# A change to a kernel

A Trainium2 kernel in Tile for eight cores. Each change is traced through the code before it is run; then its result is given, and at the end why.

## The inputs

From the reference program:

~~~python
kernel_name = 'mk_adaln_d2_jaxref_r8_2eeb36'
~~~

The reference program's inputs, by name, type and shape, before any split over the cores:

~~~text
L0_attn_x: bfloat16 [16, 512, 128]
L0_attn_Wq: bfloat16 [128, 512]
L0_attn_Wk: bfloat16 [128, 512]
L0_attn_Wv: bfloat16 [128, 512]
L0_attn_Wout: bfloat16 [512, 128]
L0_attn_bout: bfloat16 [128]
L0_ffn_w_gate: bfloat16 [128, 8]
L0_ffn_w_expert: bfloat16 [128, 128]
L0_ffn_b_expert: bfloat16 [128]
L0_c: bfloat16 [16, 128]
L0_wmod: bfloat16 [128, 768]
L1_attn_Wq: bfloat16 [128, 128]
L1_attn_Wk: bfloat16 [128, 128]
L1_attn_Wv: bfloat16 [128, 128]
L1_attn_bias_table: bfloat16 [255, 16]
L1_attn_ln_gamma: bfloat16 [128]
L1_attn_ln_beta: bfloat16 [128]
L1_ffn_w_router: bfloat16 [128, 8]
L1_ffn_w_gating: bfloat16 [128, 8]
L1_ffn_w_gate: bfloat16 [8, 128, 512]
L1_ffn_w_up: bfloat16 [8, 128, 512]
L1_ffn_w_down: bfloat16 [8, 512, 128]
L1_c: bfloat16 [16, 128]
L1_wmod: bfloat16 [128, 768]
~~~

## The kernel

This version passes the check below.

~~~python
from contextlib import ExitStack
import numpy as np
import ml_dtypes
import concourse.bass as bass
import concourse.tile as tile
from concourse import mybir
F32 = mybir.dt.float32
BF = mybir.dt.bfloat16
AF = mybir.ActivationFunctionType
OP = mybir.AluOpType
AX = mybir.AxisListType
GROUP = [list(range(8))]
FORCE = 0.0
def input_shard_spec():
    return {}
def _consts():
    ident = np.eye(128, dtype=np.float32)
    ustrict = np.triu(np.ones((128, 128), np.float32), 1)
    ones = np.ones((128, 128), np.float32)
    e0 = np.zeros((128, 128), np.float32)
    e0[0, :] = 1.0
    anti = ident[::-1].copy()
    return np.concatenate([ident, ustrict, ones, e0, anti], axis=1).astype(ml_dtypes.bfloat16)
def _consts32():
    out = np.zeros((128, 16), np.float32)
    for p in range(128):
        out[p, (p // 8) % 4] = 1.0
    out[:, 4:12] = 8.0 - np.arange(8)[None, :]
    out[:, 12:16] = -0.5
    return out
def cols(k):
    return slice(256 * (k // 2) + k % 2, 256 * (k // 2) + 256, 2)
def chain(*gens):
    for g in gens:
        yield from g
def merge(main, *sides, drain=True):
    live = [list(x) + [None] * (3 - len(x)) for x in sides]
    def turn():
        for x in list(live):
            for _ in range(x[1]):
                r = next(x[0], END)
                if r is END:
                    if x[2] is None:
                        live.remove(x)
                        break
                    x[0], x[2] = x[2], None
                elif r is IDLE and x[2] is not None:
                    if next(x[2], END) is END:
                        x[2] = None
    for _ in main:
        turn()
    while live and drain:
        turn()
IDLE, END = "idle", "end"
def slow(g):
    for _ in g:
        yield
        yield
def wait(n):
    for _ in range(n):
        yield IDLE
class Kern:
    safe = False
    def __init__(self, tc, ins, out):
        self.tc, self.nc, self.ins, self.out = tc, tc.nc, ins, out
    def sb(self, shape, dt, name, pool=None):
        return (pool or self.sp).tile(shape, dt, name=name)
    def tmp(self, shape, dt, tag, bufs=1):
        return self.wp.tile(shape, dt, name=tag, tag=tag, bufs=bufs)
    def dn(self, name):
        return name + "_safe" if self.safe else name
    def b4(self):
        return self.wp.tile([128, 2080], BF, name="b4", tag="b4", bufs=9)
    def mm(self, shape, dt=F32):
        return self.pp.tile(shape, dt, name="mm", tag="mm", bufs=self.nmm)
    def st(self, shape=(128, 2, 512), dt=F32):
        return self.pp.tile(list(shape), dt, name="st", tag="st", bufs=self.nst)
    def dma(self, out, in_, eng=None):
        return (eng or self.nc.sync).dma_start(out=out, in_=in_)
    def setup(self):
        nc, ins, v, g = self.nc, self.ins, self.nc.vector, self.nc.gpsimd
        sb, dma = self.sb, self.dma
        self.mhalf = sb([128, 4], F32, "mhalf")
        g.memset(self.mhalf[:], -0.5)
        warm = self.b4()[:, 0:512]
        v.memset(warm, 0.0)
        wps = self.mm([128, 512])
        for _ in range(12):
            nc.tensor.matmul(wps[:], lhsT=warm[:, 0:128], rhs=warm, start=True, stop=True)
        nc.scalar.preload_act_table_set("exp_and_others")
        cw = nc.inline_tensor(_consts(), name=self.dn("cst_bf"))
        cst = sb([128, 640], BF, "cst")
        dma(cst[:], cw[:, :], nc.scalar)
        self.ident, self.ustrict, self.ones, self.e0, self.anti = (cst[:, i * 128:(i + 1) * 128] for i in range(5))
        self.wmod = [sb([128, 768], BF, f"wmod{l}") for l in range(2)]
        dma(self.wmod[0][:, 0:256], ins["L0_wmod"][:, 0:256], nc.scalar)
        pid = self.pid = nc.sync.partition_id()
        self.x0 = []
        def loadx(s):
            x0 = sb([128, 4, 128], BF, f"x0_{s}")
            src = ins["L0_attn_x"][:, :, :][bass.ds(pid + 8 * s, 1), :, :]
            dma(x0[:].rearrange("p (kk j) d -> p kk (j d)", j=2), src.rearrange("o (kk p j) d -> (o p) kk (j d)", kk=2, j=2))
            self.x0.append(x0)
        def load(name, shape, src, eng=None):
            t = sb(shape, BF, name)
            dma(t[:], src, eng)
            return t
        loadx(0)
        cc = sb([128, 4], BF, "cc")
        for l in range(2):
            src = ins[f"L{l}_c"][:, :].rearrange("(s r) d -> r d s", s=2)[bass.ds(pid, 1), :, :]
            dma(cc[:, 2 * l:2 * l + 2], src.rearrange("o d s -> (o d) s"))
        self.wq = load("wq", [128, 512], ins["L0_attn_Wq"][:, :], nc.scalar)
        self.wk = load("wk", [128, 512], ins["L0_attn_Wk"][:, :], nc.scalar)
        self.wv = load("wv", [128, 512], ins["L0_attn_Wv"][:, :])
        loadx(1)
        dma(self.wmod[0][:, 256:768], ins["L0_wmod"][:, 256:768])
        dma(self.wmod[1][:], ins["L1_wmod"][:, :])
        cw32 = nc.inline_tensor(_consts32(), name=self.dn("cst_f32"))
        c32 = sb([128, 16], F32, "c32")
        dma(c32[:], cw32[:, :])
        self.hmask = c32[:, 0:4]
        self.erank = c32[:, 4:12]
        rm = nc.inline_tensor(np.tril(np.ones((8, 8), np.float32), -1).reshape(8, 1, 8), name=self.dn("rmask_t"))
        self.rmask = sb([128, 8], F32, "rmask")
        dma(self.rmask[:], rm[:, :, :][bass.ds(pid, 1), :, :].rearrange("o a r -> (o a) r").to_broadcast([128, 8]))
        self.wout = load("wout", [128, 4, 128], ins["L0_attn_Wout"][:, :].rearrange("(c p) d -> p c d", p=128))
        self.wg0 = load("wg0", [128, 8], ins["L0_ffn_w_gate"][:, :])
        self.we0 = load("we0", [128, 128], ins["L0_ffn_w_expert"][:, :])
        def loadrow(name, n=128):
            t = sb([128, n], BF, name + "_r")
            dma(t[:], ins[name][:].unsqueeze(0).to_broadcast([128, n]))
            return t
        self.bout = loadrow("L0_attn_bout")
        self.be0 = loadrow("L0_ffn_b_expert")
        self.w1 = {n: load(f"w1{n}", [128, 128], ins[f"L1_attn_W{n}"][:, :]) for n in "qkv"}
        tab = self.tab = sb([128, 2, 16], BF, "tab")
        g.memset(tab[:], 0.0)
        bt = ins["L1_attn_bias_table"]
        dma(tab[:, 0, :], bt[0:128, :])
        dma(tab[0:127, 1, :], bt[128:255, :])
        self.gam = loadrow("L1_attn_ln_gamma")
        self.bet = loadrow("L1_attn_ln_beta")
        wr = sb([128, 16], BF, "wr")
        dma(wr[:, 0:8], ins["L1_ffn_w_router"][:, :])
        dma(wr[:, 8:16], ins["L1_ffn_w_gating"][:, :])
        self.wr = wr
        self.tbrow = sb([128, 16], BF, "tbrow")
        dma(self.tbrow[:], bt[254:255, :].to_broadcast([128, 16]))
        e1 = sb([128, 4], F32, "sc_e")
        nc.scalar.activation(e1[:], cc[:], AF.Exp, scale=-1.0)
        v.tensor_scalar(e1[:], e1[:], 1.0, None, OP.add)
        v.reciprocal(e1[:], e1[:])
        self.sc = sb([128, 4], BF, "sc")
        v.tensor_tensor(self.sc[:], cc[:], e1[:], OP.mult)
        self.modP = [sb([128, 6, 2], F32, f"modP{l}") for l in range(2)]
        self.modcols(0, 0, 2)
        self.vaug0 = []
        for s in range(2):
            t = self.b4()[:].rearrange("p (c h d) -> p c h d", c=4, h=8)
            g.memset(t[:, :, :, 64:65], 1.0)
            self.vaug0.append(t)
    def modcols(self, l, a, b):
        nc, v = self.nc, self.nc.vector
        ps = self.mm([128, 6, 2])
        for i in range(a, b):
            nc.tensor.matmul(ps[:, i, :], lhsT=self.wmod[l][:, i * 128:(i + 1) * 128], rhs=self.sc[:, 2 * l:2 * l + 2], start=True, stop=True)
        m = self.modP[l]
        v.tensor_copy(m[:, a:b, :], ps[:, a:b, :])
        for i in (1, 4):
            if a <= i < b:
                v.tensor_scalar(m[:, i, :], m[:, i, :], 1.0, None, OP.add)
    def gates(self, s):
        nc, v, g, sb, sc = self.nc, self.nc.vector, self.nc.gpsimd, self.sb, self.sc
        ps = self.mm([128, 3, 128])
        for i, (l, idx) in enumerate(((0, 2), (0, 5), (1, 2))):
            nc.tensor.matmul(ps[:, i, :], lhsT=sc[:, 2 * l + s:2 * l + s + 1].to_broadcast([128, 128]), rhs=self.wmod[l][:, idx * 128:(idx + 1) * 128], start=True, stop=True)
        raw = self.tmp([128, 3, 128], F32, "gBr")
        v.tensor_copy(raw[:], ps[:])
        yield
        gB = self.tmp([128, 3, 128], F32, "gB", 2)
        self.clamp(gB[:], raw[:], [128, 3, 128], "gBt")
        yield
        wo = sb([128, 4, 128], BF, f"woutG{s}")
        g.tensor_tensor(wo[:], self.wout[:], gB[:, 0, :].unsqueeze(1).to_broadcast([128, 4, 128]), OP.mult)
        b0 = self.tmp([128, 128], BF, "bias0")
        g.tensor_tensor(b0[:], self.bout[:], gB[:, 0, :], OP.mult)
        x0b = sb([128, 4, 128], F32, f"x0b{s}")
        g.tensor_tensor(x0b[:], self.x0[s][:], b0[:].unsqueeze(1).to_broadcast([128, 4, 128]), OP.add)
        yield
        we = sb([128, 128], BF, f"weG{s}")
        g.tensor_tensor(we[:], self.we0[:], gB[:, 1, :], OP.mult)
        b1 = sb([128, 128], BF, f"bias1{s}")
        g.tensor_tensor(b1[:], self.be0[:], gB[:, 1, :], OP.mult)
        yield
        gg = sb([128, 128], F32, f"gg{s}")
        g.tensor_tensor(gg[:], self.gam[:], gB[:, 2, :], OP.mult)
        gbt = sb([128, 128], F32, f"gbt{s}")
        g.tensor_tensor(gbt[:], self.bet[:], gB[:, 2, :], OP.mult)
        self.woutG.append(wo)
        self.x0b.append(x0b)
        self.weG.append(we)
        self.bias1.append(b1)
        self.gg.append(gg)
        self.gbeta.append(gbt)
        yield
    def setup2(self):
        self.woutG, self.weG, self.x0b, self.bias1, self.gg, self.gbeta = [], [], [], [], [], []
        self.modcols(0, 2, 6)
        yield
        yield from self.gates(0)
    def setup3(self):
        nc, ins, v, g = self.nc, self.ins, self.nc.vector, self.nc.gpsimd
        sb, dma, sc = self.sb, self.dma, self.sc
        self.modcols(1, 0, 6)
        yield
        self.vaug1, self.vb = [], []
        for s in range(2):
            t = sb([128, 4, 16, 32], BF, f"vaug1_{s}")
            g.memset(t[:], 0.0)
            g.memset(t[:, :, :, 8:9], 1.0)
            self.vaug1.append(t)
            t = sb([128, 2, 16, 32], BF, f"vb_{s}")
            g.memset(t[:], 0.0)
            self.vb.append(t)
        self.w1T = {}
        for n in "qkv":
            ps = self.mm([128, 128], BF)
            nc.tensor.transpose(ps[:], self.w1[n][:], self.ident)
            t = sb([128, 128], BF, f"w1T{n}")
            if n == "v":
                v.tensor_copy(t[:].rearrange("p (s b d) -> p s b d", s=4, b=4), ps[:].rearrange("p (b s d) -> p s b d", s=4, b=4))
            else:
                v.tensor_copy(t[:], ps[:])
            self.w1T[n] = t
            yield
        yield from self.gates(1)
        self.gbP = sb([128, 2], F32, "gbP")
        self.clamp(self.gbP[:], self.modP[1][:, 5, :], [128, 2], "gbPt")
        ps = self.mm([16, 2, 128], BF)
        for i in range(2):
            nc.tensor.transpose(ps[:, i, :], self.tab[:, i, :], self.ident)
        ext = sb([16, 512], BF, "ext")
        g.memset(ext[:], 0.0)
        t254 = sb([16, 1], F32, "t254")
        v.tensor_copy(t254[:], ps[:, 1, 126:127])
        v.tensor_scalar(ext[:, 0:255], ps[:].rearrange("h a b -> h (a b)")[:, 0:255], t254[:], None, OP.subtract)
        extd = nc.dram_tensor(self.dn("extd"), [16, 512], BF)
        dma(extd[:, :], ext[:])
        TB = sb([128, 16, 384], BF, "TB")
        ed = extd[:, :]
        dma(TB[:], bass.AP(ed.tensor, 0, [[1, 128], [512, 16], [1, 384]]))
        self.TB = TB
        t254p = sb([128, 4, 4, 8], BF, "t254p")
        g.tensor_copy(t254p[:], self.tbrow[:].rearrange("p (b s) -> p s b", s=4).unsqueeze(3).to_broadcast([128, 4, 4, 8]))
        self.t254p = t254p
        yield
    def clamp(self, out, in_, shape, name):
        v = self.nc.vector
        a = self.tmp(shape, F32, name + "a")
        b = self.tmp(shape, F32, name + "b")
        v.tensor_scalar(a[:], in_, 0.0, 2.0, OP.is_ge, OP.mult)
        v.scalar_tensor_tensor(b[:], in_, -1.0, in_, OP.mult, OP.max)
        v.tensor_scalar(b[:], b[:], 0.25, None, OP.max)
        v.scalar_tensor_tensor(out, a[:], -1.0, b[:], OP.add, OP.mult)
    def load_late(self, after):
        ins = self.ins
        E = mybir.EngineType
        for name, shape, src in (
            ("wg", [128, 8, 512], ins["L1_ffn_w_gate"][:, :, :].rearrange("e h f -> h e f")),
            ("wu", [128, 8, 512], ins["L1_ffn_w_up"][:, :, :].rearrange("e h f -> h e f")),
            ("wd", [128, 8, 4, 128], ins["L1_ffn_w_down"][:, :, :].rearrange("e (c p) h -> p e c h", p=128)),
        ):
            t = self.sb(shape, BF, name)
            d = self.dma(t[:], src)
            self.after(d, after)
            setattr(self, name, t)
    def after(self, a, b):
        self.tc.add_manual_dep(a.ins, b.ins.name, mybir.DependencyInfo(mybir.DependencyClass.NoSync, mybir.DependencyReason.DATA), reason="order")
    def stats(self, xt, mv, rs, z, name, first=None):
        nc, v, g = self.nc, self.nc.vector, self.nc.gpsimd
        st = self.sb([128, 2, 6], F32, f"{name}_st{z}")
        ks = slice(2 * z, 2 * z + 2)
        for k in range(2):
            i = v.bn_stats(st[:, k, :], xt[:, 2 * z + k, :])
            if first is not None:
                self.after(i, first)
        for k in range(2):
            v.bn_aggr(mv[:, 2 * z + k, :], st[:, k, :])
        g.tensor_scalar(rs[:, ks], mv[:, ks, 1], 1e-5, None, OP.add)
        g.tensor_tensor(rs[:, ks], rs[:, ks], self.mhalf[:, 0:2], OP.pow)
    def ln_mod_T(self, xt, l, s, which, name, first=None, lat=4, on_act=False):
        nc, v = self.nc, self.nc.vector
        mv = self.sb([128, 4, 2], F32, name + "_mv")
        rs = self.sb([128, 4], F32, name + "_rs")
        xn = self.tmp([128, 4, 128], BF, "xn", 2)
        for z in range(2):
            self.stats(xt, mv, rs, z, name, first)
            if lat:
                yield IDLE
        for k in range(4):
            v.tensor_scalar(xn[:, k, :], xt[:, k, :], mv[:, k, 0:1], rs[:, k:k + 1], OP.subtract, OP.mult)
        yield from wait(max(lat - 2, 0))
        hT = self.sb([128, 512], BF, name + "_hT")
        m = self.modP[l]
        sc, sh = m[:, 3 * which + 1, s:s + 1], m[:, 3 * which, s:s + 1]
        for kk in range(2):
            ps = self.mm([128, 2, 128], BF)
            for j in range(2):
                nc.tensor.transpose(ps[:, j, :], xn[:, 2 * kk + j, :], self.ident)
            o = hT[:, 256 * kk:256 * kk + 256].rearrange("d (p j) -> d j p", j=2)
            if on_act and kk == 1:
                nc.scalar.activation(o, ps[:], AF.Identity, bias=sh, scale=sc)
            else:
                v.tensor_scalar(o, ps[:], sc, sh, OP.mult, OP.add)
            yield
        return hT
    def l0_shift(self, qT, kT):
        return None
    def l1_shift(self, q1, km):
        return None
    def shift(self, out, neg, base, n, i):
        pass
    def l0_pre(self, s):
        nc, v = self.nc, self.nc.vector
        hT = yield from self.ln_mod_T(self.x0[s], 0, s, 0, f"l0a{s}", self.first_exp if s else None, 4 if s else 0)
        qT, kT = (self.b4()[:, 0:2048].rearrange("p (m t) -> p m t", m=4) for _ in range(2))
        self.q0[s], self.k0[s] = qT, kT
        def qk(m):
            for w, t in ((self.wq, qT), (self.wk, kT)):
                ps = self.mm([128, 512])
                nc.tensor.matmul(ps[:], lhsT=w[:, m * 128:(m + 1) * 128], rhs=hT[:], start=True, stop=True)
                if w is self.wk and (s == 0 or m == 0):
                    nc.scalar.copy(t[:, m, :], ps[:])
                else:
                    v.tensor_copy(t[:, m, :], ps[:])
                yield
        yield from qk(0)
        for c in range(4):
            ps = self.mm([128, 512])
            nc.tensor.matmul(ps[:], lhsT=hT[:, c * 128:(c + 1) * 128], rhs=self.wv[:], start=True, stop=True)
            v.tensor_copy(self.vaug0[s][:, c, :, 0:64], ps[:].rearrange("p (h d) -> p h d", h=8))
            yield
        self.rest[s] = chain(*(qk(m) for m in range(1, 4)))
        if s == 0:
            yield from self.rest[s]
    def l0_attn(self, s):
        nc, v = self.nc, self.nc.vector
        qT, kT, va = self.q0[s], self.k0[s], self.vaug0[s]
        rec = self.rec[:, s, 0:32].rearrange("p (h k) -> p h k", k=4)
        on = self.b4()[:, 0:2048].rearrange("p (k f) -> p k f", k=4)
        self.on[s] = on
        Ps, acc = {}, None
        shift = self.l0_shift(qT, kT)
        for i in range(18):
            if i < 16:
                m, c = i // 4, i % 4
                st = self.st()
                for a in range(2):
                    nc.tensor.matmul(st[:, a, :], lhsT=kT[64 * a:64 * a + 64, m, c * 128:(c + 1) * 128], rhs=qT[64 * a:64 * a + 64, m, :], start=True, stop=not self.safe)
                    self.shift(st[:, a, :], shift, 64 * a, 64, m)
                P = Ps[i] = self.wp.tile([128, 2, 512], BF, name="P", tag="P", bufs=7)
                e = nc.scalar.activation(P[:], st[:], AF.Exp, scale=0.125)
                if self.first_exp is None:
                    self.first_exp = e
            yield
            if i >= 2:
                m, c = (i - 2) // 4, (i - 2) % 4
                P = Ps.pop(i - 2)
                if c == 0:
                    acc = self.st()
                for a in range(2):
                    for k in range(4):
                        nc.tensor.matmul(acc[:, a, k * 65:k * 65 + 65], lhsT=P[:, a, cols(k)], rhs=va[:, c, 2 * m + a, :], start=(c == 0 and k == 0), stop=(c == 3), skip_group_check=True)
                if c == 3 and m == 3:
                    for a in range(2):
                        av = acc[:, a, 0:260].rearrange("p (k d) -> p k d", d=65)
                        v.reciprocal(rec[:, 6 + a, :], av[:, :, 64])
                        v.tensor_tensor(on[:, :, 384 + a * 64:448 + a * 64], av[:, :, 0:64], rec[:, 6 + a, :].unsqueeze(2).to_broadcast([128, 4, 64]), OP.mult)
                elif c == 3:
                    raw = self.tmp([128, 2, 4, 65], F32, "raw", 2)
                    v.tensor_copy(raw[:].rearrange("p a k d -> p a (k d)"), acc[:, :, 0:260])
                    v.reciprocal(rec[:, 2 * m:2 * m + 2, :], raw[:, :, :, 64])
                    g = nc.gpsimd
                    for a in range(2):
                        g.tensor_tensor(on[:, :, m * 128 + a * 64:m * 128 + a * 64 + 64], raw[:, a, :, 0:64], rec[:, 2 * m + a, :].unsqueeze(2).to_broadcast([128, 4, 64]), OP.mult)
            yield
    def l0_post(self, s):
        nc, v = self.nc, self.nc.vector
        on = self.on[s]
        oT = self.b4()[:, 0:2048].rearrange("p (m k t) -> p m k t", m=4, k=4)
        for m in range(4):
            if m == 3:
                yield from wait(3 - s)
            ps = self.mm([128, 4, 128], BF)
            for k in range(4):
                nc.tensor.transpose(ps[:, k, :], on[:, k, m * 128:(m + 1) * 128], self.ident)
            v.tensor_copy(oT[:, m, :, :], ps[:])
            if s or m == 1:
                yield
        x1 = self.x0b[s]
        for z in range(2):
            ps = self.mm([128, 2, 128])
            for k in range(2):
                for m in range(4):
                    nc.tensor.matmul(ps[:, k, :], lhsT=oT[:, m, 2 * z + k, :], rhs=self.woutG[s][:, m, :], start=(m == 0), stop=(m == 3))
            v.tensor_tensor(x1[:, 2 * z:2 * z + 2, :], ps[:], self.x0b[s][:, 2 * z:2 * z + 2, :], OP.add)
            if s and z == 0:
                yield
        self.x1[s] = x1
        yield
    def l0_route(self, s):
        nc, v, g = self.nc, self.nc.vector, self.nc.gpsimd
        hT = yield from self.ln_mod_T(self.x1[s], 0, s, 1, f"l0b{s}", None, 6 - s)
        self.h2T[s] = hT
        ps = self.mm([128, 4, 8])
        for k in range(4):
            nc.tensor.matmul(ps[:, k, :], lhsT=hT[:, cols(k)], rhs=self.wg0[:], start=True, stop=True)
        sb = lambda sh, dt, n: self.sb(sh, dt, f"{n}_{s}")
        bc = lambda t: t.unsqueeze(2).to_broadcast([128, 4, 8])
        mx = sb([128, 4], F32, "r_mx")
        v.tensor_reduce(mx[:], ps[:], AX.X, OP.max)
        lm = sb([128, 4, 8], F32, "r_lm")
        v.tensor_tensor(lm[:], ps[:], bc(mx[:]), OP.subtract)
        ex = sb([128, 4, 8], F32, "r_ex")
        nc.scalar.activation(ex[:], lm[:], AF.Exp)
        sc = sb([128, 4, 8], F32, "r_sc")
        v.scalar_tensor_tensor(sc[:], lm[:], 0.0, self.erank.unsqueeze(1).to_broadcast([128, 4, 8]), OP.is_ge, OP.mult)
        m2 = sb([128, 4], F32, "r_m2")
        v.tensor_reduce(m2[:], sc[:], AX.X, OP.max)
        mask = sb([128, 4, 8], BF, "r_mask")
        v.tensor_tensor(mask[:], sc[:], bc(m2[:]), OP.is_equal)
        yield from wait(2)
        pc = self.mm([128, 5, 8])
        for k in range(4):
            nc.tensor.matmul(pc[:, 4, :], lhsT=self.ones, rhs=mask[:, k, :], start=(k == 0), stop=(k == 3))
        cnt = sb([128, 8], F32, "r_cnt")
        v.tensor_copy(cnt[:], pc[:, 4, :])
        every = sb([128, 8, 8], F32, "r_every")
        with self.tc.collective(replica_groups=GROUP, shared_outs=[every[:]], sems=1) as cc:
            (recv,) = cc.sems
            inc = cc.remote_dma_broadcast_einops(every[:], cnt[:], remote_sem=recv, repeat="R p f -> S p R f")
            cc.wait_inc(recv, inc, acquire=[every[:]])
        pl = self.mm([128, 4, 8])
        for k in range(4):
            kk = 2 * (k // 2)
            nc.tensor.matmul(pl[:, kk:kk + 2, :], lhsT=self.ustrict, rhs=mask[:, k:k + 1, :].to_broadcast([128, 2, 8]), start=(k == 0), stop=False, skip_group_check=True)
        for k in range(2):
            nc.tensor.matmul(pl[:, 2:4, :], lhsT=self.ones, rhs=mask[:, k:k + 1, :].to_broadcast([128, 2, 8]), start=False, stop=False, skip_group_check=True)
            nc.tensor.matmul(pl[:, 2 * k + 1, :], lhsT=self.ident, rhs=mask[:, 2 * k, :], start=False, stop=(k == 1), skip_group_check=True)
        loc = sb([128, 4, 8], F32, "r_loc")
        v.tensor_copy(loc[:], pl[:])
        gate = sb([128, 4], F32, "r_gate")
        v.tensor_reduce(gate[:], ex[:], AX.X, OP.add)
        v.reciprocal(gate[:], gate[:])
        self.route[s] = (mask, gate, loc, every)
        yield
    def l0_ffn(self, s):
        nc, v, g = self.nc, self.nc.vector, self.nc.gpsimd
        mask, gate, loc, every = self.route[s]
        sb = lambda sh, dt, n: self.sb(sh, dt, f"{n}_{s}")
        part = sb([128, 8, 8], F32, "r_part")
        v.tensor_tensor(part[:], every[:], self.rmask[:].unsqueeze(2).to_broadcast([128, 8, 8]), OP.mult)
        if s == 0:
            self.every0 = every
        else:
            v.tensor_tensor(part[:], part[:], self.every0[:], OP.add)
        off = sb([128, 8], F32, "r_off")
        v.tensor_reduce(off[:], part[:].rearrange("p r e -> p e r"), AX.X, OP.add)
        yield from wait(3)
        v.tensor_tensor(loc[:], loc[:], off[:].unsqueeze(1).to_broadcast([128, 4, 8]), OP.add)
        kp = sb([128, 4, 8], F32, "r_kp")
        v.scalar_tensor_tensor(kp[:], loc[:], 99.5, mask[:], OP.is_lt, OP.mult)
        fac = sb([128, 4], F32, "r_fac")
        v.tensor_reduce(fac[:], kp[:], AX.X, OP.add)
        v.tensor_tensor(fac[:], fac[:], gate[:], OP.mult)
        ps = self.mm([128, 4, 128])
        for k in range(4):
            nc.tensor.matmul(ps[:, k, :], lhsT=self.h2T[s][:, cols(k)], rhs=self.weG[s][:], start=True, stop=False)
            nc.tensor.matmul(ps[:, k, :], lhsT=self.e0, rhs=self.bias1[s][:], start=False, stop=True)
        x2 = sb([128, 4, 128], F32, "x2")
        for k in range(4):
            v.scalar_tensor_tensor(x2[:, k, :], ps[:, k, :], fac[:, k:k + 1], self.x1[s][:, k, :], OP.mult, OP.add)
        self.x2[s] = x2
        yield
    def l1_pre(self, s):
        nc, v, g = self.nc, self.nc.vector, self.nc.gpsimd
        hT = yield from self.ln_mod_T(self.x2[s], 1, s, 0, f"l1a{s}", None, 5, s == 0)
        q1 = self.sb([128, 512], BF, f"q1_{s}")
        k1 = self.sb([128, 512], BF, f"k1_{s}")
        if s:
            yield
        km = self.b4()[:, 0:2048].rearrange("p (m t) -> p m t", m=4)
        ps = self.mm([128, 512])
        nc.tensor.matmul(ps[:], lhsT=self.w1T["q"][:], rhs=hT[:], start=True, stop=True)
        v.tensor_copy(q1[:], ps[:])
        if s:
            yield
        ps = self.mm([128, 512])
        nc.tensor.matmul(ps[:], lhsT=self.w1T["k"][:], rhs=hT[:], start=True, stop=True)
        if s == 0:
            nc.scalar.activation(km[:, 0, :], ps[:], AF.Copy, scale=self.hmask[:, 0:1])
        else:
            v.tensor_scalar(km[:, 0, :], ps[:], self.hmask[:, 0:1], None, OP.mult)
        v.tensor_copy(k1[:], ps[:])
        for i in range(1, 4):
            v.tensor_scalar(km[:, i, :], k1[:], self.hmask[:, i:i + 1], None, OP.mult)
        yield
        if s:
            yield
        ps = self.mm([128, 4, 128])
        for c in range(4):
            nc.tensor.matmul(ps[:, c, :], lhsT=hT[:, c * 128:(c + 1) * 128], rhs=self.w1T["v"][:], start=True, stop=True)
        va = self.vaug1[s]
        v.tensor_copy(va[:].rearrange("p c h d -> p (c h) d")[:, :, 0:8], ps[:].rearrange("p c (h d) -> p (c h) d", d=8))
        x2b = self.sb([128, 4, 128], F32, f"x2b_{s}")
        yield
        pr = self.mm([128, 2, 16, 8])
        for i in range(2):
            nc.tensor.matmul(pr[:, i], lhsT=self.anti, rhs=va[:, 2 + i, :, 0:8], start=True, stop=True)
        vb = self.vb[s]
        v.tensor_copy(vb[:].rearrange("p c h d -> p (c h) d")[:, :, 9:17], pr[:].rearrange("p c h d -> p (c h) d"))
        cbc = self.sb([128, 128], F32, f"cbc_{s}")
        self.l1[s] = (q1, km, va, vb, cbc, x2b)
    def l1_const(self, s):
        nc, v, g = self.nc, self.nc.vector, self.nc.gpsimd
        q1, km, va, vb, cbc, x2b = self.l1[s]
        v254 = self.tmp([128, 4, 128], BF, "v254")
        v.tensor_tensor(v254[:].rearrange("p c (h d) -> p c h d", d=8), va[:, :, :, 0:8], self.t254p[:].rearrange("p s b d -> p (s b) d").unsqueeze(1).to_broadcast([128, 4, 16, 8]), OP.mult)
        yield
        pb = self.mm([128, 128])
        for c in range(4):
            nc.tensor.matmul(pb[:], lhsT=self.ones, rhs=v254[:, c, :], start=(c == 0), stop=(c == 3))
        v.tensor_copy(cbc[:], pb[:])
        for k in range(4):
            g.tensor_tensor(x2b[:, k, :], self.x2[s][:, k, :], self.gbeta[s][:], OP.add)
        yield
    def l1_attn(self, s):
        nc, v, g = self.nc, self.nc.vector, self.nc.gpsimd
        q1, km, va, vb, cbc, x2b = self.l1[s]
        scale = 128 ** -0.5
        o1 = self.tmp([128, 4, 128], F32, "o1", 2)
        units = [(ss, c) for ss in range(4) for c in range(4)]
        rec = self.rec[:, s, 32:96].rearrange("p (z k h) -> p z k h", z=4, k=4)
        Ps, acc, late = {}, None, []
        shift = self.l1_shift(q1, km)
        def norm(ss, aT):
            ps = self.mm([128, 4, 4, 32], BF)
            for k in range(4):
                nc.tensor.transpose(ps[:, k].rearrange("p b d -> p (b d)"), aT[:, cols(k)], self.ident)
            v.reciprocal(rec[:, ss], ps[:, :, :, 8])
            os_ = o1[:, :, ss * 32:ss * 32 + 32]
            ov = os_.rearrange("p k (h d) -> p k h d", d=8)
            v.tensor_tensor(ov, ps[:, :, :, 0:8], rec[:, ss].unsqueeze(3).to_broadcast([128, 4, 4, 8]), OP.mult)
            v.tensor_tensor(ov, ps[:, :, :, 9:17], ov, OP.add)
            (v if ss == 3 else g).tensor_tensor(os_, os_, cbc[:, ss * 32:ss * 32 + 32].unsqueeze(1).to_broadcast([128, 4, 32]), OP.add)
        for i in range(17):
            if i < 16:
                ss, c = units[i]
                sts = [self.st() for _ in range(2)]
                for b in range(4):
                    nc.tensor.matmul(sts[b // 2][:, b % 2, :], lhsT=km[32 * b:32 * b + 32, ss, c * 128:(c + 1) * 128], rhs=q1[32 * b:32 * b + 32, :], start=True, stop=not self.safe)
                    self.shift(sts[b // 2][:, b % 2, :], shift, 32 * b, 32, ss)
                Ps[i] = []
                for bp in range(2):
                    P = self.wp.tile([128, 2, 512], BF, name="P", tag="P", bufs=7)
                    self.last_exp = nc.scalar.activation(P[:], sts[bp][:], AF.Exp, scale=scale)
                    Ps[i].append(P)
            yield
            if i >= 1:
                ss, c = units[i - 1]
                P2 = Ps.pop(i - 1)
                if c == 0:
                    acc = self.mm([128, 512])
                for b in range(4):
                    nc.tensor.matmul(acc[32 * b:32 * b + 32, :], lhsT=va[:, c, ss * 4 + b, :], rhs=P2[b // 2][:, b % 2, :], start=(c == 0), stop=False, skip_group_check=True, tile_position=(0, 32 * b))
                if c >= 2:
                    for b in range(4):
                        u0 = 128 * (3 - c)
                        nc.tensor.matmul(acc[32 * b:32 * b + 32, 0:256], lhsT=vb[:, c - 2, ss * 4 + b, :], rhs=self.TB[:, 4 * b + ss, u0:u0 + 256], start=False, stop=(c == 3), skip_group_check=True, tile_position=(0, 32 * b))
                if c == 2 and late:
                    norm(*late.pop())
                if c == 3:
                    aT = self.wp.tile([128, 512], BF, name="aT", tag="aT", bufs=2)
                    v.tensor_copy(aT[:], acc[:])
                    late.append((ss, aT))
            yield
        self.tail[s] = lambda: norm(*late.pop())
        self.o1[s] = o1
    def l1_post(self, s):
        nc, v, g = self.nc, self.nc.vector, self.nc.gpsimd
        x2b = self.l1[s][5]
        self.tail[s]()
        yield IDLE
        o1 = self.o1[s]
        mv = self.sb([128, 4, 2], F32, f"l1n{s}_mv")
        rs = self.sb([128, 4], F32, f"l1n{s}_rs")
        x3 = self.x3[s] = self.sb([128, 4, 128], F32, f"x3_{s}")
        for z in range(2):
            self.stats(o1, mv, rs, z, f"l1n{s}")
            yield IDLE
        perm = lambda t: t.rearrange("p (b s d) -> p s b d", b=4, s=4)
        nat = lambda t: t.rearrange("p (s b d) -> p s b d", b=4, s=4)
        for k in range(4):
            e = g if k % 2 else v
            v.tensor_scalar(o1[:, k, :], o1[:, k, :], mv[:, k, 0:1], rs[:, k:k + 1], OP.subtract, OP.mult)
            e.tensor_tensor(nat(o1[:, k, :]), nat(o1[:, k, :]), perm(self.gg[s][:]), OP.mult)
            e.tensor_tensor(perm(x3[:, k, :]), nat(o1[:, k, :]), perm(x2b[:, k, :]), OP.add)
            if k % 2:
                yield IDLE
        yield IDLE
    def ffn_pre(self, s):
        nc, v, g = self.nc, self.nc.vector, self.nc.gpsimd
        hT = yield from self.ln_mod_T(self.x3[s], 1, s, 1, f"l1b{s}", None, 5)
        sb = lambda sh, dt, n: self.sb(sh, dt, f"{n}_{s}")
        ps = self.mm([128, 4, 2, 8])
        for k in range(4):
            nc.tensor.matmul(ps[:, k].rearrange("p a e -> p (a e)"), lhsT=hT[:, cols(k)], rhs=self.wr[:], start=True, stop=True)
        mx = sb([128, 4, 2], F32, "f_mx")
        v.tensor_reduce(mx[:], ps[:], AX.X, OP.max)
        lm = sb([128, 4, 2, 8], F32, "f_lm")
        v.tensor_tensor(lm[:], ps[:], mx[:].unsqueeze(3).to_broadcast([128, 4, 2, 8]), OP.subtract)
        er = sb([128, 2, 4, 8], F32, "f_er")
        nc.scalar.activation(er[:, 0], lm[:, :, 0, :], AF.Exp)
        e = nc.scalar.activation(er[:, 1], lm[:, :, 1, :], AF.Exp, scale=10.0)
        self.last_sm = e
        sr = sb([128, 2, 4], F32, "f_sr")
        v.tensor_reduce(sr[:], er[:], AX.X, OP.add)
        p = sb([128, 4, 8], F32, "f_p")
        v.tensor_tensor(p[:], er[:, 0], er[:, 1], OP.mult)
        sp_ = sb([128, 4], F32, "f_sp")
        v.tensor_reduce(sp_[:], p[:], AX.X, OP.add)
        q = sb([128, 4], F32, "f_q")
        v.tensor_tensor(q[:], sr[:, 0], sr[:, 1], OP.mult)
        v.scalar_tensor_tensor(sp_[:], q[:], 1e-9, sp_[:], OP.mult, OP.add)
        v.reciprocal(sp_[:], sp_[:])
        cw = sb([128, 4, 8], BF, "f_cw")
        v.tensor_tensor(cw[:], p[:], sp_[:].unsqueeze(2).to_broadcast([128, 4, 8]), OP.mult)
        self.ffn_in[s] = (hT, xs := sb([128, 8, 512], BF, "f_xs"))
        yield from wait(1 if s else 2)
        self.xs_gen[s] = self.xs_make(s, cw, hT, xs)
    def xs_make(self, s, cw, hT, xs):
        nc, v = self.nc, self.nc.vector
        for e_ in range(8):
            ps = self.mm([128, 4, 128])
            for k in range(4):
                nc.tensor.matmul(ps[:, k, :], lhsT=cw[:, k, e_:e_ + 1].to_broadcast([128, 128]), rhs=self.ident, start=True, stop=True)
            o = xs[:, e_, :].rearrange("d (kk p j) -> d kk j p", kk=2, j=2)
            h = hT[:].rearrange("d (kk p j) -> d kk j p", kk=2, j=2)
            for kk in range(2):
                v.tensor_tensor(o[:, kk], ps[:, 2 * kk:2 * kk + 2, :], h[:, kk], OP.mult)
            self.nxs[s] = e_ + 1
            yield
            if s == 0:
                yield
    def u_pre(self, s):
        nc, v = self.nc, self.nc.vector
        hT, xs = self.ffn_in[s]
        for e in range(8):
            ut = self.b4()[:, 0:2048].rearrange("p (f t) -> p f t", f=4)
            for f in range(4):
                u = self.mm([128, 512])
                nc.tensor.matmul(u[:], lhsT=self.wu[:, e, f * 128:(f + 1) * 128], rhs=xs[:, e, :], start=True, stop=True)
                v.tensor_copy(ut[:, f, :], u[:])
                self.ut[s, e, f] = ut
                yield
                yield
    def out_part(self, s, kk, acc, n):
        nc, v = self.nc, self.nc.vector
        w = 256 * n
        fo = self.tmp([128, w], BF, f"fo{n}")
        v.tensor_scalar(fo[:], acc, self.gbP[:, s:s + 1], None, OP.mult)
        yield
        ps = self.mm([128, 2 * n, 128], BF)
        for k in range(2 * n):
            nc.tensor.transpose(ps[:, k, :], fo[:, cols(k)], self.ident)
        y = self.tmp([128, w], BF, f"y{n}")
        v.tensor_tensor(y[:].rearrange("p (k d) -> p k d", d=128), ps[:], self.x3[s][:, 2 * kk:2 * kk + 2 * n, :], OP.add)
        ev = self.tmp([128, 8, 512], BF, "big") if n == 2 or kk else self.tmp([128, 8, w], BF, "ev")
        ev = ev[:].rearrange("p r w -> p (r w)")[:, 0:8 * w].rearrange("p (r w) -> p r w", r=8)
        with self.tc.collective(replica_groups=GROUP, shared_outs=[ev], sems=1) as cc:
            (recv,) = cc.sems
            inc = cc.remote_dma_broadcast_einops(ev, y[:], remote_sem=recv, repeat="R p f -> S p R f")
            cc.wait_inc(recv, inc, acquire=[ev])
        if (s, kk) == (1, 1):
            self.decide()
        for z in range(2):
            for i in range(n):
                r = 256 * (kk + i)
                o = self.out[8 * s + 4 * z:8 * s + 4 * z + 4, r:r + 256, :].rearrange("r (p j) d -> p r (j d)", j=2)
                self.dma(o, ev[:, 4 * z:4 * z + 4, 256 * i:256 * i + 256], (nc.sync, nc.scalar)[z if kk == 1 else 0])
        yield
    def silu(self, sg, gp):
        i = self.nc.scalar.activation(sg[:], gp[:], AF.Silu)
        self.after(i, self.last_exp)
    def ffn(self, need):
        nc, v, g = self.nc, self.nc.vector, self.nc.gpsimd
        units = [(0, e, slice(0, 512), range(2 * fp, 2 * fp + 2)) for e in range(8) for fp in range(2)]
        units += [(1, e, slice(256 * kk, 256 * kk + 256), range(4)) for kk in range(2) for e in range(8)]
        sgs, hs = {}, {}
        def tile_p(w):
            return self.wp.tile([128, 1024 // w, w], BF, name="P", tag="P", bufs=7)
        def gate(i):
            s, e, tk, fs = units[i]
            w = tk.stop - tk.start
            gp = self.st([128, 1024 // w, w])
            for n, f in enumerate(fs):
                nc.tensor.matmul(gp[:, n, :], lhsT=self.wg[:, e, f * 128:(f + 1) * 128], rhs=self.ffn_in[s][0][:, tk], start=True, stop=True)
            sgs[i] = tile_p(w)
            self.silu(sgs[i], gp)
        def up(i):
            s, e, tk, fs = units[i]
            w = tk.stop - tk.start
            n = 512 // w
            need(s, e, fs)
            sg = sgs.pop(i)
            hs[i] = hh = tile_p(w)
            if (s, e, fs[-1]) in self.ut:
                v.tensor_tensor(hh[:], self.ut[s, e, fs[0]][:, fs[0]:fs[-1] + 1, :], sg[:], OP.mult)
                return
            for a in range(2):
                part = slice(n * a, n * a + n)
                if (s, e, fs[a]) in self.ut:
                    v.tensor_tensor(hh[:, part], self.ut[s, e, fs[a]][:, fs[a]:fs[a] + 1, :], sg[:, part], OP.mult)
                    continue
                u = self.mm([128, n, w])
                for z in range(n):
                    f = fs[n * a + z]
                    nc.tensor.matmul(u[:, z, :], lhsT=self.wu[:, e, f * 128:(f + 1) * 128], rhs=self.ffn_in[s][1][:, e, tk], start=True, stop=True)
                if a:
                    us = self.wp.tile([128, n, w], BF, name="aT", tag="aT", bufs=2)
                    nc.scalar.copy(us[:], u[:])
                    u = us
                (g if a and s == 0 and e > 2 else v).tensor_tensor(hh[:, part], u[:], sg[:, part], OP.mult)
        def down(i):
            s, e, tk, fs = units[i]
            w = tk.stop - tk.start
            if e == 0 and fs[0] == 0:
                self.acc = self.pp.tile([128, 512], F32, name="acc", tag="acc", bufs=1)
            acc = self.acc[:, 0:w]
            hh = hs.pop(i)
            for n, f in enumerate(fs):
                nc.tensor.matmul(acc, lhsT=self.wd[:, e, f, :], rhs=hh[:, n, :], start=(e == 0 and f == 0), stop=(e == 7 and f == 3))
            if e == 7 and fs[-1] == 3:
                self.outs.append(self.out_part(s, tk.start // 256, acc, w // 256))
                next(self.outs[-1])
        gate(0)
        yield
        for i in range(len(units)):
            if i + 1 < len(units):
                gate(i + 1)
            yield
            up(i)
            if i >= 2:
                down(i - 2)
            yield
        down(len(units) - 2)
        down(len(units) - 1)
    def outputs(self):
        for i in range(3):
            while len(self.outs) <= i:
                yield
            yield from chain(wait(2 if i < 2 else 0), self.outs[i])
    def verdict(self):
        nc, v = self.nc, self.nc.vector
        rec = self.rec[:].rearrange("p s n -> p (s n)")
        ok = self.tmp([128, 192], F32, "v_ok")
        v.tensor_scalar(ok[:], rec, 1e-30, None, OP.is_ge)
        v.scalar_tensor_tensor(ok[:], rec, 1e30, ok[:], OP.is_le, OP.mult)
        n = self.tmp([128, 1], F32, "v_n")
        v.tensor_reduce(n[:], ok[:], AX.X, OP.add)
        nb = self.tmp([128, 1], BF, "v_nb")
        v.tensor_scalar(nb[:], n[:], -1.0, 192.0, OP.mult, OP.add)
        yield from wait(2)
        ps = self.mm([128, 1])
        nc.tensor.matmul(ps[:], lhsT=self.ones, rhs=nb[:], start=True, stop=True)
        cnt = self.tmp([128, 1], F32, "v_cnt")
        v.tensor_copy(cnt[:], ps[:])
        every = self.tmp([128, 8, 1], F32, "v_every")
        with self.tc.collective(replica_groups=GROUP, shared_outs=[every[:]], sems=1) as cc:
            (recv,) = cc.sems
            inc = cc.remote_dma_broadcast_einops(every[:], cnt[:], remote_sem=recv, repeat="R p f -> S p R f")
            cc.wait_inc(recv, inc, acquire=[every[:]])
        tot = self.tmp([128, 1], F32, "v_tot")
        v.tensor_reduce(tot[:], every[:].rearrange("p r o -> p (r o)"), AX.X, OP.add)
        flag = self.sb([128, 1], mybir.dt.int32, "v_flag")
        v.tensor_scalar(flag[:], tot[:], FORCE, None, OP.add)
        self.flagt = flag
    def decide(self):
        if not self.safe:
            self.flag = self.nc.values_load(self.flagt[0:1, 0:1], min_val=0, max_val=1 << 20, skip_runtime_bounds_check_because="a count of at most 8 * 128 * 192 rows")
    def run(self):
        tc = self.tc
        with tc.sbuf_pool(name="sp", bufs=1) as self.sp, tc.sbuf_pool(name="wp", bufs=1) as self.wp, ExitStack() as self.stack:
            self.psum(2, 3)
            self.x1, self.x2, self.x3, self.h2T, self.route, self.l1, self.ffn_in, self.on, self.o1, self.q0, self.k0 = ({} for _ in range(11))
            self.rec = self.sb([128, 2, 96], F32, "rec")
            self.first_exp = None
            self.ut, self.fin, self.rest, self.xs_gen, self.nxs = {}, {}, {}, {}, {0: 0, 1: 0}
            self.tail, self.outs = {}, []
            with tc.manual_schedule(engines={mybir.EngineType.PE}):
                self.body()
    def psum(self, nmm, nst):
        self.stack.close()
        self.pp = self.stack.enter_context(self.tc.psum_pool(name="pp", bufs=1, reuse_waits="tile"))
        self.nmm, self.nst = nmm, nst
        self.mm([128, 512])
    def body(self):
        tc = self.tc
        self.setup()
        pre = self.l0_pre(0)
        for _ in range(8):
            next(pre)
        merge(self.l0_attn(0), (chain(pre, self.l0_pre(1), self.setup2()), 1))
        self.load_late(self.first_exp)
        merge(self.l0_attn(1), (chain(self.l0_post(0), self.l0_route(0), self.l0_ffn(0), self.l1_pre(0)), 1, self.setup3()), (slow(self.rest[1]), 1))
        merge(self.l1_attn(0), (chain(self.l0_post(1), self.l0_route(1), self.l0_ffn(1), self.l1_pre(1)), 1, self.l1_const(0)))
        def up0():
            yield from self.xs_gen[0]
            yield from self.u_pre(0)
        def pre1():
            yield from slow(self.l1_post(1))
            yield from slow(self.ffn_pre(1))
            yield from slow(self.xs_gen[1])
        p = [chain(self.l1_post(0), self.ffn_pre(0), up0()), pre1()]
        merge(self.l1_attn(1), (p[0], 1, self.l1_const(1)), drain=False)
        self.psum(3, 2)
        def need(s, e, fs):
            while self.nxs[s] <= e and (s, e, fs[-1]) not in self.ut:
                next(p[s])
        merge(self.ffn(need), (p[1], 1), (self.outputs(), 1), (chain(wait(14), self.verdict()), 1))
def drive(g):
    for _ in g:
        pass
class Safe(Kern):
    safe = True
    def neg(self, mx):
        nc, v = self.nc, self.nc.vector
        neg = self.b4()[:, 0:512]
        for k in range(4):
            ps = self.mm([128, 128], BF)
            nc.tensor.transpose(ps[:], mx[:, k, :], self.ident)
            v.tensor_copy(neg[:, cols(k)], ps[:])
        return neg
    def rowmax(self, n, lhsT, rhs):
        nc, v = self.nc, self.nc.vector
        mx = self.b4()[:, 0:512].rearrange("p (k c) -> p k c", k=4)
        v.memset(mx, 0.0)
        for g in range(128 // n):
            rows = slice(n * g, n * g + n)
            for i in range(4):
                for k in range(4):
                    ps = self.mm([128, 512])
                    nc.tensor.matmul(ps[:], lhsT=lhsT(rows, i, k), rhs=rhs(rows, i), start=True, stop=True)
                    r = self.tmp([128, 1], F32, "s_mx", 4)
                    v.tensor_reduce(r[:], ps[:], AX.X, OP.max)
                    v.tensor_scalar(mx[:, k, n * g + i:n * g + i + 1], r[:], -1.0, None, OP.mult)
        return self.neg(mx)
    def l0_shift(self, qT, kT):
        return self.rowmax(64, lambda r, i, k: qT[r, i, cols(k)], lambda r, i: kT[r, i, :])
    def l1_shift(self, q1, km):
        return self.rowmax(32, lambda r, i, k: q1[r, cols(k)], lambda r, i: km[r, i, :])
    def shift(self, out, neg, base, n, i):
        r = slice(base, base + n)
        self.nc.tensor.matmul(out, lhsT=self.ident[r, base + i:base + i + 1].to_broadcast([n, 128]), rhs=neg[r, :], start=False, stop=True)
    def body(self):
        self.setup()
        drive(self.setup2())
        for s in range(2):
            drive(self.l0_pre(s))
            if s:
                drive(self.rest[s])
            drive(self.l0_attn(s))
            if s == 0:
                self.load_late(self.first_exp)
                drive(self.setup3())
            for g in (self.l0_post(s), self.l0_route(s), self.l0_ffn(s), self.l1_pre(s), self.l1_const(s)):
                drive(g)
        for s in range(2):
            drive(self.l1_attn(s))
            drive(self.l1_post(s))
            drive(self.ffn_pre(s))
            drive(self.xs_gen[s])
        self.psum(3, 2)
        drive(self.ffn(lambda s, e, fs: None))
        drive(self.outputs())
def kernel(tc, ins, outs):
    k = Kern(tc, ins, outs[0])
    k.run()
    with tc.If(k.flag > 0):
        Safe(tc, ins, outs[0]).run()
~~~

## The check

Each version is built for the chip and then run in the instruction-level simulator with its race detector on. The run must end, and the outputs must be finite and agree with the reference within bounds. A version can fail by a data race, a semaphore race, a deadlock, NaN or inf, wrong values, a read of memory that it has not written, or a refusal by the build. The simulator fills memory that was never written with NaN and refuses most reads of bytes that still belong to an earlier tile. Tile gives a tile its slot at its first write; tiles of one tag take their slots in the order in which the code first writes them, while other ready work may be reordered; a deadlock over slots is found when the kernel is built.

## Change 1, to the kernel above

~~~diff
--- before.py
+++ after.py
@@ -287,8 +287,7 @@
                 self.after(i, first)
         for k in range(2):
             v.bn_aggr(mv[:, 2 * z + k, :], st[:, k, :])
-        g.tensor_scalar(rs[:, ks], mv[:, ks, 1], 1e-5, None, OP.add)
-        g.tensor_tensor(rs[:, ks], rs[:, ks], self.mhalf[:, 0:2], OP.pow)
+        g.tensor_scalar(rs[:, ks], mv[:, ks, 1], 1e-5, -0.5, OP.add, OP.pow)
     def ln_mod_T(self, xt, l, s, which, name, first=None, lat=4, on_act=False):
         nc, v = self.nc, self.nc.vector
         mv = self.sb([128, 4, 2], F32, name + "_mv")
~~~

### Trace

1. The diff has one hunk, in `stats`. The pair `g.tensor_scalar(rs[:, ks], mv[:, ks, 1], 1e-5, None, OP.add)` and `g.tensor_tensor(rs[:, ks], rs[:, ks], self.mhalf[:, 0:2], OP.pow)` becomes one `g.tensor_scalar(..., 1e-5, -0.5, OP.add, OP.pow)`. It touches `rs` (SBUF, [128, 4] F32), `mv` (SBUF, [128, 4, 2] F32) and the last readers of `mhalf`. No PSUM bank, pool tag, explicit semaphore or loop bound is altered.

2. Indices. For z = 0, `ks = slice(0, 2)`; for z = 1, `ks = slice(2, 4)`; there is no further trip. `mv[:, ks, 1]` is [128, 2] with an element step of 2, and `rs[:, ks]` is [128, 2] contiguous. Both shapes are those of the removed first instruction, so the access stays inside both tiles.

3. Are the input bytes written first? `v.bn_aggr(mv[:, 2 * z + k, :], st[:, k, :])` writes mv[:, 0] and mv[:, 1] for z = 0, and mv[:, 2] and mv[:, 3] for z = 1. The variance in column 1 therefore exists before the GpSimd read. It is a cross-engine dependence through a tracked tile, for which Tile emits the semaphore.

4. Which waits go with the removed instruction? It read rs from the preceding Pool instruction and mhalf from `g.memset(self.mhalf[:], -0.5)`. Both dependences vanish with their reads. The consumer, `v.tensor_scalar(xn[:, k, :], xt[:, k, :], mv[:, k, 0:1], rs[:, k:k + 1], OP.subtract, OP.mult)`, now depends on the fused writer of the same rs bytes. In `l1_post` the reader of `rs[:, k:k + 1]` is likewise VectorE. Neither place loses its producer.

5. Does mhalf, now never read, break anything? It is written by one memset and holds 16 bytes of data per partition in `sp`, with bufs=1. No later slot waits on a reader of it, and space is unchanged. The `c32[:, 12:16]` columns are already written without a reader.

6. Values. The two operators apply in order: var + 1e-5, then the power -0.5. For var = 1 that gives about 0.999995; for var = 0 it gives about 316.2, finite. Variance is non-negative, so the base is positive. The Trainium skill's VectorE page describes an immediate as fp32, but that statement concerns VectorE. If accepted with its nominal meaning on GpSimd, the arithmetic equals the removed pair.

7. Placement. Both operands are in SBUF, so the ban on GpSimd touching PSUM is not met. F32 slices start at multiples of 4 bytes: mv[:, 0, 1] at byte 4, mv[:, 2, 1] at byte 20, and rs at bytes 0 and 8.

8. Is the instruction legal on this engine? The new form is a GpSimd tensor_scalar with `pow` as second operator and an immediate exponent. Other GpSimd calls are `tensor_tensor` with mult, add and pow, `tensor_copy`, memset, and the removed single-operator `tensor_scalar` add. No printed GpSimd line uses pow in a tensor_scalar form. The exponent was instead materialised as `self.mhalf`, a whole tile filled with -0.5 at the start of setup, and a second instruction was spent on it for every half of every layer norm. The Trainium skill does not say which operators GpSimd accepts in each instruction form.

9. Reach of that question: `stats` runs from `ln_mod_T` and `l1_post`, and is traced first in `l0_pre(0)`. A refusal of the operator-engine pair would occur at build, before any value is simulated. The `Safe` branch uses the same helper, so no alternate path avoids it.

10. Weighing: data flow, order, bounds and values all close by steps 2 to 7. The open place is the operator form of step 8. The code's costly detour through a constant tile makes a refusal of pow in a GpSimd tensor_scalar the likelier failure, though the printed lines do not prove one. A pass is the main alternative, resting on the fused instruction being accepted with the same arithmetic. The forecast is a build refusal, with considerable uncertainty.

Verdict before the run: the build refuses it (chance of passing: 40 in 100).

### Result

The version was refused by the build.

~~~text
AssertionError: tensor_scalar on nc.gpsimd: op0=add and op1=pow must each be one of bypass, add, subtract, mult, max, min, is_equal, is_gt, is_ge, is_le, is_lt, the Pool engine's TENSOR_SCALAR op set (neuron-cc: NCC_IXCG966 "Instruction engine check failed (Pool)"; a bit-vector op pair is a Vector-engine-only form there, NCC_IBIR766). not_equal and the bit-vector ops run on nc.vector.tensor_scalar; divide, pow, mod and abs_max on neither engine's tensor_scalar
~~~

## Why change 1 failed

Another version passed the same check. Against the failing version:

~~~diff
--- before.py
+++ after.py
@@ -287,7 +287,8 @@
                 self.after(i, first)
         for k in range(2):
             v.bn_aggr(mv[:, 2 * z + k, :], st[:, k, :])
-        g.tensor_scalar(rs[:, ks], mv[:, ks, 1], 1e-5, -0.5, OP.add, OP.pow)
+        g.tensor_scalar(rs[:, ks], mv[:, ks, 1], 1e-5, None, OP.add)
+        g.tensor_tensor(rs[:, ks], rs[:, ks], self.mhalf[:, 0:2], OP.pow)
     def ln_mod_T(self, xt, l, s, which, name, first=None, lat=4, on_act=False):
         nc, v = self.nc, self.nc.vector
         mv = self.sb([128, 4, 2], F32, name + "_mv")
@@ -390,7 +391,7 @@
         oT = self.b4()[:, 0:2048].rearrange("p (m k t) -> p m k t", m=4, k=4)
         for m in range(4):
             if m == 3:
-                yield from wait(3 - s)
+                yield from wait(3 - 3 * s)
             ps = self.mm([128, 4, 128], BF)
             for k in range(4):
                 nc.tensor.transpose(ps[:, k, :], on[:, k, m * 128:(m + 1) * 128], self.ident)
@@ -466,7 +467,7 @@
             v.tensor_tensor(part[:], part[:], self.every0[:], OP.add)
         off = sb([128, 8], F32, "r_off")
         v.tensor_reduce(off[:], part[:].rearrange("p r e -> p e r"), AX.X, OP.add)
-        yield from wait(3)
+        yield from wait(3 - 2 * s)
         v.tensor_tensor(loc[:], loc[:], off[:].unsqueeze(1).to_broadcast([128, 4, 8]), OP.add)
         kp = sb([128, 4, 8], F32, "r_kp")
         v.scalar_tensor_tensor(kp[:], loc[:], 99.5, mask[:], OP.is_lt, OP.mult)
@@ -487,14 +488,10 @@
         hT = yield from self.ln_mod_T(self.x2[s], 1, s, 0, f"l1a{s}", None, 5, s == 0)
         q1 = self.sb([128, 512], BF, f"q1_{s}")
         k1 = self.sb([128, 512], BF, f"k1_{s}")
-        if s:
-            yield
         km = self.b4()[:, 0:2048].rearrange("p (m t) -> p m t", m=4)
         ps = self.mm([128, 512])
         nc.tensor.matmul(ps[:], lhsT=self.w1T["q"][:], rhs=hT[:], start=True, stop=True)
         v.tensor_copy(q1[:], ps[:])
-        if s:
-            yield
         ps = self.mm([128, 512])
         nc.tensor.matmul(ps[:], lhsT=self.w1T["k"][:], rhs=hT[:], start=True, stop=True)
         if s == 0:
~~~

The change folds two GpSimd instructions into `g.tensor_scalar(rs[:, ks], mv[:, ks, 1], 1e-5, -0.5, OP.add, OP.pow)`. While the kernel is built, the builder tests both operators of a GpSimd `tensor_scalar` against a fixed list: bypass, add, subtract, mult, max, min and five comparisons. `add` is in it and `pow` is not, so the assertion stops the build at the first call of `stats`, which comes from `l0_pre(0)` through `ln_mod_T`. Shapes, data order and arithmetic play no part.

The rule comes from the message. The message adds that `pow` runs on neither engine's `tensor_scalar`, so the refusal concerns the operator in this form, not only the choice of engine.

The first hunk of the repair cures it. The add stays a one-operator `tensor_scalar`, and the power returns to `g.tensor_tensor(rs[:, ks], rs[:, ks], self.mhalf[:, 0:2], OP.pow)`, whose exponent is a tensor filled by `g.memset(self.mhalf[:], -0.5)`. That form passes the check in the original kernel as well.

The trace in hindsight. The forecast was right. Step 8 decided it: it singled out `pow` as the second operator of a GpSimd `tensor_scalar` and noted that the passing code spends a tile and an extra instruction to avoid that form. Step 8 rested on inference from the code's detour, and step 10 said that the printed lines do not prove a refusal. The message settles that doubt: `pow` is outside the set and `add` inside it. The question about values in step 6 stays not run, because no program was built.

To carry over. When two GpSimd instructions are fused into one two-operator `tensor_scalar`, check each operator against that instruction's own allowed set; `pow` being accepted in `tensor_tensor` does not carry over.
